# Start-up and tail rescheduling: tensor-engine warm-up, later weight loads, finer steps for one unit, and layer-1 closing statistics taken inside the residual add

A Trainium2 kernel in raw Bass, reviewed for correctness before it was run.

## The reference

~~~python
import numpy as np
import jax
import jax.numpy as jnp
def _softmax(x, axis=-1):
    return jax.nn.softmax(x, axis=axis)
def _gelu(x):
    return jax.nn.gelu(x, approximate=True)
def _silu(x):
    return jax.nn.silu(x)
def _sigmoid(x):
    return jax.nn.sigmoid(x)
def _layernorm(x, axis=-1, eps=1e-05):
    m = jnp.mean(x, axis=axis, keepdims=True)
    v = jnp.var(x, axis=axis, keepdims=True)
    return (x - m) / jnp.sqrt(v + eps)
def _scatter_add(tgt, idx, src, axis=0):
    return tgt.at[idx].add(src)
def _segment_sum(src, seg, n):
    return jax.ops.segment_sum(src, seg, n)
kernel_name = 'mk_cond_seq_d2_seqx_r4_04b5e0'
def setup_inputs(seed: int=0):
    np.random.seed(seed)
    _w = jnp.asarray
    def _rec_inputs():
        import jax
        import jax.numpy as jnp
        _rk = jax.random.key(seed)
        x = 7.22e-05 + 1 * jax.random.normal(jax.random.fold_in(_rk, 1), (2, 1024, 256), jnp.float32)
        _lenS = 1024 - jax.random.randint(jax.random.fold_in(_rk, 7), (2,), 0, max(1, 1024 // 4) + 1, jnp.int32)
        _lenS2 = 1024 - jax.random.randint(jax.random.fold_in(_rk, 8), (2,), 0, max(1, 1024 // 4) + 1, jnp.int32)
        cond_1024 = 0.00782532 + 1.00527 * jax.random.normal(jax.random.fold_in(_rk, 11), (2, 256), jnp.float32)
        _validS = jnp.arange(1024)[None, :] < _lenS[:, None]
        _validS2 = jnp.arange(1024)[None, :] < _lenS2[:, None]
        _causal = jnp.tril(jnp.ones((1024, 1024), dtype=bool))
        mask_BxS_bk1 = jnp.broadcast_to(_validS[:, :], (2, 1024))
        return (x, cond_1024, mask_BxS_bk1)
    x, cond_1024, mask_BxS_bk1 = _rec_inputs()
    def _L0_cond_setup():
        import jax, jax.numpy as jnp
        import numpy as np
        B, N, C = (8, 256, 256)
        H = 16
        HD = C // H
        MLP = 4 * C
        EPS = 1e-06
        def _layernorm(x):
            mu = jnp.mean(x, axis=-1, keepdims=True)
            var = jnp.mean((x - mu) ** 2, axis=-1, keepdims=True)
            return (x - mu) * jax.lax.rsqrt(var + EPS)
        def _modulate(x, shift, scale):
            return x * (1.0 + scale[:, None, :]) + shift[:, None, :]
        def _attention(x, padding_mask, qkv_w, qkv_b, proj_w, proj_b):
            b, n, cdim = x.shape
            qkv = x @ qkv_w.T + qkv_b
            qkv = qkv.reshape(b, n, 3, H, HD).transpose(2, 0, 3, 1, 4)
            q, k, v = (qkv[0], qkv[1], qkv[2])
            scale = HD ** (-0.5)
            attn = jnp.einsum('bhnd,bhmd->bhnm', q, k) * scale
            mask = padding_mask[:, None, :] & padding_mask[:, :, None]
            attn = jnp.where(mask[:, None, :, :], attn, -1000000000.0)
            attn = jax.nn.softmax(attn, axis=-1)
            out = jnp.einsum('bhnm,bhmd->bhnd', attn, v)
            out = out.transpose(0, 2, 1, 3).reshape(b, n, cdim)
            return out @ proj_w.T + proj_b
        key = jax.random.key(seed)
        ks = jax.random.split(key, 12)
        x = jax.random.normal(ks[0], (B, N, C), dtype=jnp.float32)
        c = jax.random.normal(ks[1], (B, C), dtype=jnp.float32)
        lengths = jax.random.randint(ks[2], (B,), N // 2, N + 1)
        padding_mask = jnp.arange(N)[None, :] < lengths[:, None]
        s = 0.02
        qkv_w = jax.random.normal(ks[3], (3 * C, C), dtype=jnp.float32) * s
        qkv_b = jnp.zeros((3 * C,), dtype=jnp.float32)
        proj_w = jax.random.normal(ks[4], (C, C), dtype=jnp.float32) * s
        proj_b = jnp.zeros((C,), dtype=jnp.float32)
        fc1_w = jax.random.normal(ks[5], (MLP, C), dtype=jnp.float32) * s
        fc1_b = jnp.zeros((MLP,), dtype=jnp.float32)
        fc2_w = jax.random.normal(ks[6], (C, MLP), dtype=jnp.float32) * s
        fc2_b = jnp.zeros((C,), dtype=jnp.float32)
        ada_w = jax.random.normal(ks[7], (6 * C, C), dtype=jnp.float32) * s
        ada_b = jnp.zeros((6 * C,), dtype=jnp.float32)
        return {'x': x, 'c': c, 'padding_mask': padding_mask, 'qkv_w': qkv_w, 'qkv_b': qkv_b, 'proj_w': proj_w, 'proj_b': proj_b, 'fc1_w': fc1_w, 'fc1_b': fc1_b, 'fc2_w': fc2_w, 'fc2_b': fc2_b, 'ada_w': ada_w, 'ada_b': ada_b}
    _L0_cond_all = _L0_cond_setup()
    _L0_cond_in = {k: v for k, v in _L0_cond_all.items() if k in ('qkv_w', 'qkv_b', 'proj_w', 'proj_b', 'fc1_w', 'fc1_b', 'fc2_w', 'fc2_b', 'ada_w', 'ada_b')}
    del _L0_cond_all
    def _L1_cond_setup():
        import jax, jax.numpy as jnp
        import numpy as np
        EPS = 1e-05
        def _sln(h, w, ln_g, ln_b, Wg, bg, Wb, bb):
            mu = jnp.mean(h, axis=-1, keepdims=True)
            var = jnp.mean((h - mu) ** 2, axis=-1, keepdims=True)
            ln = (h - mu) / jnp.sqrt(var + EPS) * ln_g + ln_b
            gamma = (w @ Wg.T + bg)[:, None, :]
            beta = (w @ Wb.T + bb)[:, None, :]
            return gamma * ln + beta
        key = jax.random.key(seed)
        ks = jax.random.split(key, 20)
        B, N, D = (4, 256, 256)
        F = 4 * D
        s = lambda fan: 1.0 / np.sqrt(fan)
        inp = {'hidden': jax.random.normal(ks[0], (B, N, D), jnp.float32), 'w': jax.random.normal(ks[1], (B, D), jnp.float32), 'ln_g': jnp.ones((D,), jnp.float32), 'ln_b': jnp.zeros((D,), jnp.float32), 'Wg': jax.random.normal(ks[2], (D, D), jnp.float32) * s(D), 'bg': jnp.zeros((D,), jnp.float32), 'Wb': jax.random.normal(ks[3], (D, D), jnp.float32) * s(D), 'bb': jnp.zeros((D,), jnp.float32), 'Wqkv': jax.random.normal(ks[4], (3 * D, D), jnp.float32) * s(D), 'bqkv': jnp.zeros((3 * D,), jnp.float32), 'Wp': jax.random.normal(ks[5], (D, D), jnp.float32) * s(D), 'bp': jnp.zeros((D,), jnp.float32), 'W1': jax.random.normal(ks[6], (F, D), jnp.float32) * s(D), 'b1': jnp.zeros((F,), jnp.float32), 'W2': jax.random.normal(ks[7], (D, F), jnp.float32) * s(F), 'b2': jnp.zeros((D,), jnp.float32), 'num_heads': 16}
        return inp
    _L1_cond_all = _L1_cond_setup()
    _L1_cond_in = {k: v for k, v in _L1_cond_all.items() if k in ('ln_g', 'ln_b', 'Wg', 'bg', 'Wb', 'bb', 'Wqkv', 'bqkv', 'Wp', 'bp', 'W1', 'b1', 'W2', 'b2')}
    del _L1_cond_all
    return {'x': x, 'cond_1024': cond_1024, 'mask_BxS_bk1': mask_BxS_bk1, 'L0_cond_qkv_w': _L0_cond_in['qkv_w'], 'L0_cond_qkv_b': _L0_cond_in['qkv_b'], 'L0_cond_proj_w': _L0_cond_in['proj_w'], 'L0_cond_proj_b': _L0_cond_in['proj_b'], 'L0_cond_fc1_w': _L0_cond_in['fc1_w'], 'L0_cond_fc1_b': _L0_cond_in['fc1_b'], 'L0_cond_fc2_w': _L0_cond_in['fc2_w'], 'L0_cond_fc2_b': _L0_cond_in['fc2_b'], 'L0_cond_ada_w': _L0_cond_in['ada_w'], 'L0_cond_ada_b': _L0_cond_in['ada_b'], 'L1_cond_ln_g': _L1_cond_in['ln_g'], 'L1_cond_ln_b': _L1_cond_in['ln_b'], 'L1_cond_Wg': _L1_cond_in['Wg'], 'L1_cond_bg': _L1_cond_in['bg'], 'L1_cond_Wb': _L1_cond_in['Wb'], 'L1_cond_bb': _L1_cond_in['bb'], 'L1_cond_Wqkv': _L1_cond_in['Wqkv'], 'L1_cond_bqkv': _L1_cond_in['bqkv'], 'L1_cond_Wp': _L1_cond_in['Wp'], 'L1_cond_bp': _L1_cond_in['bp'], 'L1_cond_W1': _L1_cond_in['W1'], 'L1_cond_b1': _L1_cond_in['b1'], 'L1_cond_W2': _L1_cond_in['W2'], 'L1_cond_b2': _L1_cond_in['b2']}
def reference(x, cond_1024, mask_BxS_bk1, L0_cond_qkv_w, L0_cond_qkv_b, L0_cond_proj_w, L0_cond_proj_b, L0_cond_fc1_w, L0_cond_fc1_b, L0_cond_fc2_w, L0_cond_fc2_b, L0_cond_ada_w, L0_cond_ada_b, L1_cond_ln_g, L1_cond_ln_b, L1_cond_Wg, L1_cond_bg, L1_cond_Wb, L1_cond_bb, L1_cond_Wqkv, L1_cond_bqkv, L1_cond_Wp, L1_cond_bp, L1_cond_W1, L1_cond_b1, L1_cond_W2, L1_cond_b2):
    import jax
    import jax.numpy as jnp
    def _L0_cond_ref(x, c, padding_mask, qkv_w, qkv_b, proj_w, proj_b, fc1_w, fc1_b, fc2_w, fc2_b, ada_w, ada_b):
        import jax, jax.numpy as jnp
        import numpy as np
        B, N, C = (8, 256, 256)
        H = 16
        HD = C // H
        MLP = 4 * C
        EPS = 1e-06
        def _layernorm(x):
            mu = jnp.mean(x, axis=-1, keepdims=True)
            var = jnp.mean((x - mu) ** 2, axis=-1, keepdims=True)
            return (x - mu) * jax.lax.rsqrt(var + EPS)
        def _modulate(x, shift, scale):
            return x * (1.0 + scale[:, None, :]) + shift[:, None, :]
        def _attention(x, padding_mask, qkv_w, qkv_b, proj_w, proj_b):
            b, n, cdim = x.shape
            qkv = x @ qkv_w.T + qkv_b
            qkv = qkv.reshape(b, n, 3, H, HD).transpose(2, 0, 3, 1, 4)
            q, k, v = (qkv[0], qkv[1], qkv[2])
            scale = HD ** (-0.5)
            attn = jnp.einsum('bhnd,bhmd->bhnm', q, k) * scale
            mask = padding_mask[:, None, :] & padding_mask[:, :, None]
            attn = jnp.where(mask[:, None, :, :], attn, -1000000000.0)
            attn = jax.nn.softmax(attn, axis=-1)
            out = jnp.einsum('bhnm,bhmd->bhnd', attn, v)
            out = out.transpose(0, 2, 1, 3).reshape(b, n, cdim)
            return out @ proj_w.T + proj_b
        mod = jax.nn.silu(c) @ ada_w.T + ada_b
        shift_msa, scale_msa, gate_msa, shift_mlp, scale_mlp, gate_mlp = jnp.split(mod, 6, axis=1)
        h = _modulate(_layernorm(x), shift_msa, scale_msa)
        x = x + gate_msa[:, None, :] * _attention(h, padding_mask, qkv_w, qkv_b, proj_w, proj_b)
        h = _modulate(_layernorm(x), shift_mlp, scale_mlp)
        h = jax.nn.gelu(h @ fc1_w.T + fc1_b, approximate=True) @ fc2_w.T + fc2_b
        x = x + gate_mlp[:, None, :] * h
        return x
    def _L1_cond_ref(hidden, w, ln_g, ln_b, Wg, bg, Wb, bb, Wqkv, bqkv, Wp, bp, W1, b1, W2, b2, num_heads):
        import jax, jax.numpy as jnp
        import numpy as np
        EPS = 1e-05
        def _sln(h, w, ln_g, ln_b, Wg, bg, Wb, bb):
            mu = jnp.mean(h, axis=-1, keepdims=True)
            var = jnp.mean((h - mu) ** 2, axis=-1, keepdims=True)
            ln = (h - mu) / jnp.sqrt(var + EPS) * ln_g + ln_b
            gamma = (w @ Wg.T + bg)[:, None, :]
            beta = (w @ Wb.T + bb)[:, None, :]
            return gamma * ln + beta
        B, N, D = hidden.shape
        hd = D // num_heads
        h = _sln(hidden, w, ln_g, ln_b, Wg, bg, Wb, bb)
        qkv = (h @ Wqkv.T + bqkv).reshape(B, N, num_heads, hd, 3)
        q = jnp.moveaxis(qkv[..., 0], 2, 1)
        k = jnp.moveaxis(qkv[..., 1], 2, 1)
        v = jnp.moveaxis(qkv[..., 2], 2, 1)
        energy = jnp.einsum('bhqd,bhkd->bhqk', q, k)
        att = jax.nn.softmax(energy, axis=-1) / D ** 0.5
        out = jnp.einsum('bhqk,bhkd->bhqd', att, v)
        out = jnp.moveaxis(out, 1, 2).reshape(B, N, D)
        out = out @ Wp.T + bp
        h1 = out + hidden
        h2 = _sln(h1, w, ln_g, ln_b, Wg, bg, Wb, bb)
        return h2 + h1
    x = _L0_cond_ref(x, cond_1024, mask_BxS_bk1, L0_cond_qkv_w, L0_cond_qkv_b, L0_cond_proj_w, L0_cond_proj_b, L0_cond_fc1_w, L0_cond_fc1_b, L0_cond_fc2_w, L0_cond_fc2_b, L0_cond_ada_w, L0_cond_ada_b)
    x = _L1_cond_ref(x, cond_1024, L1_cond_ln_g, L1_cond_ln_b, L1_cond_Wg, L1_cond_bg, L1_cond_Wb, L1_cond_bb, L1_cond_Wqkv, L1_cond_bqkv, L1_cond_Wp, L1_cond_bp, L1_cond_W1, L1_cond_b1, L1_cond_W2, L1_cond_b2, 16)
    return x
_drawn_inputs = setup_inputs
def setup_inputs(seed=0):
    import zlib
    import numpy as np
    out = dict(_drawn_inputs(seed))
    spreads = {'L0_cond_qkv_b': (0.0, 0.8),
     'L0_cond_proj_b': (0.0, 0.368),
     'L0_cond_fc1_b': (0.0, 0.8),
     'L0_cond_fc2_b': (0.0, 0.493),
     'L0_cond_ada_b': (0.0, 0.518),
     'L1_cond_ln_g': (1.0, 0.2),
     'L1_cond_ln_b': (0.0, 0.338),
     'L1_cond_bg': (0.0, 0.351),
     'L1_cond_bb': (0.0, 0.352),
     'L1_cond_bqkv': (0.0, 2.0),
     'L1_cond_bp': (0.0, 0.377),
     'L1_cond_b1': (0.0, 0.1),
     'L1_cond_b2': (0.0, 0.1)}
    factors = {'L0_cond_qkv_w': 8.0, 'L0_cond_proj_w': 8.0, 'L0_cond_fc1_w': 2.688, 'L1_cond_Wqkv': 2.963}
    for name, (base, spread) in spreads.items():
        noise = np.random.default_rng([zlib.crc32(name.encode()), seed]).standard_normal(out[name].shape)
        drawn = base * np.exp(spread * noise) if base else spread * noise
        out[name] = jnp.asarray(drawn.astype(out[name].dtype))
    for name, factor in factors.items():
        out[name] = (out[name] * factor).astype(out[name].dtype)
    return out
~~~

## The kernel before

This version passed the check below.

Parts that the change does not touch are left out, as marked.

~~~python
import math
from contextlib import ExitStack
import concourse.bass as bass
from concourse import mybir
ALU = mybir.AluOpType
ACT = mybir.ActivationFunctionType
AX = mybir.AxisListType
F32 = mybir.dt.float32
BF16 = mybir.dt.bfloat16
U8 = mybir.dt.uint8
P = 128
B, N, C = 2, 1024, 256
H, HD = 16, 16
MLP = 4 * C
TT = N // P
CC = C // P
HG = 4
GROUPS = H // HG
QW = 512
QH = N // QW
TQ = QW // P
KT = N // P
ITEMS = GROUPS * QH
STEPS = ITEMS * KT
FC = MLP // P
TB = 4
BW = N // TB
LAYERS = 2
UNITS = LAYERS * B
EPS = (1e-6, 1e-5)
GELU_SCALE = (2.0 / math.pi) ** 0.5
GELU_CUBE = 0.044715
MASKED = -float(2 ** 30)
BLOCKS = (3, 2, 1)
ROW_MASK = sum(BLOCKS) * HD
ROW_MAX = ROW_MASK + 1
ROWS = ROW_MAX + 3
NA, NM, NJ = 2, 3, 2
LEAD = 12
VW = HD + 1
CW = 32
SLOTS = 3
COLS = dict(qk0=0, qk1=4, fc1=8, mod=16, lng=28, lnb=30)
NCOLS = 32
ROWV = ("v0", "v1", "proj0", "proj1", "fc2", "gate_msa", "gate_mlp", "gamma", "beta", "ln_g", "ln_b")
def schedule():
    plan = []
    def norm(u, k):
        return [[("stats", u, k, th)] for th in range(2)] + [
            x for th in range(2) for x in ([("xn", u, k, th)], [("lnT", u, k, th, cc) for cc in range(CC)])]
    def qk(u, j):
        return [("qk", u, j), ("qk", u, j + 4)]
    def after(u):
        def half(th):
            t = 4 * th
            return [[("opT", u, th, cc) for cc in range(CC)], [("proj", u, t), ("proj", u, t + 1)],
                    [("proj", u, t + 2), ("proj", u, t + 3)]]
        if u >= B:
            return [x for th in range(2) for x in (
                *half(th), [("stats", u, 1, th)], [("fin", u, 4 * th), ("fin", u, 4 * th + 1)],
                [("fin", u, 4 * th + 2), ("fin", u, 4 * th + 3)])]
        stats0, stats1, xn0, lnT0, xn1, lnT1 = norm(u, 1)
        a0, a1 = half(0), half(1)
        steps = [*a0, stats0 + a1[0], a1[1], xn0 + a1[2], lnT0 + [("bias_in", u, 1, 0)] + stats1]
        for tb in range(TB):
            f = [("fc1", u, tb, k) for k in range(4)]
            g = [("tanh", u, tb, k) for k in range(4)]
            o = [("gelu", u, tb, k) for k in range(4)]
            steps += [[f[0]], [g[0], f[1]], [o[0], g[1]], [f[2], o[1]], [g[2], f[3]], [o[2], g[3]], [o[3]],
                      [("fc2", u, tb, 0), ("fc2", u, tb, 1)]]
        n = len(steps) - 8 * TB
        steps[n + 1] += xn1 + [("bias_in", u, 1, 1)]
        steps[n + 2] += lnT1
        return steps
    def maxima(step, k):
        u, i, m = step // STEPS, step // KT % ITEMS, 4 * (step % KT) + k
        if u >= UNITS:
            return []
        return [("smax", u, i, m)] + ([("neg", u, i)] if m == 4 * KT - 1 else [])
    def max_rows(step):
        u, i = step // STEPS, step // KT % ITEMS
        return [("mrow", u, i)] if step % KT == KT - 1 and 0 <= u < UNITS else []
    stats0, stats1, xn0, lnT0, xn1, lnT1 = norm(0, 0)
    plan += [*stats0, ("silu",), *stats1, *xn0, ("mod", 0), *lnT0, ("quarter",), *xn1, *lnT1, ("mask",)]
    plan += [*qk(0, 0), *qk(0, 1), ("load", 0, 0), ("load", 0, 1)]
    stats0, stats1, xn0, lnT0, xn1, lnT1 = norm(1, 0)
    plan += [*qk(0, 2), *stats0, *[("v", 0, t) for t in range(4)], *qk(0, 3), *stats1, *[("v", 0, t) for t in range(4, TT)]]
    plan += [*xn0, ("load", 0, 2)]
    side = [lnT0, xn1, [("qk", 1, 0)], lnT1, [("qk", 1, 4)], [("mod", 1)]]
    rows = [[("rows", b, k)] for b in range(B) for k in range(2)]
    for j in (1, 5, 2, 6, 3, 7):
        side += [[("qk", 1, j)], rows.pop(0) if rows else []]
    for step in range(LEAD):
        for k in range(4):
            plan += maxima(step, k)
            if k % 2:
                plan += side.pop(0) if side else []
        plan += max_rows(step - 2)
    for steps in side:
        plan += steps
    for u in range(UNITS):
        last = u == UNITS - 1
        side = [[], []] + (after(u - 1) if u > 0 else [])
        if u == 0:
            side += [[("rows", b, k)] for b in range(B) for k in (2, 3)]
            side += [[("bias_in", b, 0, th)] for b in range(B) for th in range(2)]
        if 0 < u < UNITS - 1:
            stats0, stats1, xn0, lnT0, xn1, lnT1 = norm(u + 1, 0)
            side[-5] += stats0
            side[-3] += xn0
            side[-2] += lnT0
            side += [stats1 + qk(u + 1, 0), xn1, lnT1, qk(u + 1, 1), [], qk(u + 1, 2), [], qk(u + 1, 3)]
            side += [[("bias_in", u + 1, 0, th)] for th in range(2)]
        if last:
            end = after(u)
            side += [[]] * (7 * KT + 2 - len(side)) + end[:6]
        for i in range(ITEMS):
            for s in range(KT):
                step = u * STEPS + i * KT + s + LEAD
                extra = list(side.pop(0)) if side else []
                if i == ITEMS - 1 and s > 0 and not last:
                    extra.append(("v", u + 1, s - 1))
                if i == 0 and s == 0 and u > 0:
                    extra.append(("v", u, KT - 1))
                if s == 1 and u * ITEMS + i > 0:
                    extra.append(("oT", *divmod(u * ITEMS + i - 1, ITEMS)))
                extra += max_rows(step - 2)
                st = [("st", u, i, s, k) for k in range(4)]
                sm = [maxima(step, k) for k in range(4)]
                early, late = extra[:-2], extra[-2:]
                plan += [st[0], *sm[0], st[1], *sm[1], *early, *sm[2], st[2], *sm[3], st[3], *late]
                if u + i + s > 0:
                    n = u * STEPS + i * KT + s - 1
# ... lines 134 to 161 left out
def build(nc, x, cT, mask, adaT, WgT, WbT, qkvT0, qkvT1, projT0, projT1, fc1T, fc2T, cols, rows, out):
# ... lines 163 to 175 left out
    scratch = nc.dram_tensor("qk_parts", (2, 2, 3, C, N), BF16, kind="Internal").ap()
    mask_rows = nc.dram_tensor("mask_rows", (3, 2, N), BF16, kind="Internal").ap()
    with ExitStack() as ctx:
        def sb(name, shape, dt=F32):
            return ctx.enter_context(nc.sbuf_tensor(name, shape, dt))
        def bank(name):
            return ctx.enter_context(nc.psum_tensor(name, [P, 512], F32))
        def sem(name):
            return ctx.enter_context(nc.semaphore(name))
# ... lines 185 to 233 left out
        A = [bank(f"A{i}") for i in range(NA)]
        acc = bank("acc")
        M = [bank(f"M{i}") for i in range(NM)]
        J = [bank(f"J{i}") for i in range(NJ)]
# ... lines 238 to 283 left out
        late = counts[("st", UNITS - 1, *divmod(STEPS - LEAD, KT), 0)]
        st_banks = {n: A[(n - 1) % NA] if n < late else (A + M)[(n - late) % (NA + NM)] for n in range(1, HG * STEPS * UNITS + 1)}
        def st_before(n):
            return next((m for m in range(n - 1, max(0, n - 9), -1) if st_banks[m] is st_banks[n]), None)
        def slot(u, g):
            return (u * GROUPS + g) % SLOTS
        def kind(u):
            return u if u < B else 2
        def new_mask(u, g):
            n = u * GROUPS + g
            return n < SLOTS or kind((n - SLOTS) // GROUPS) != kind(u)
        def loads(u, g):
            n = u * GROUPS + g
            before = loads(*divmod(n - SLOTS, GROUPS)) if n >= SLOTS else 0
            return before + 2 * len(BLOCKS) + (2 if new_mask(u, g) else 0)
        def item(u, i):
            return u * ITEMS + i
        def wait_bank(eng, e):
            n = jobs[e][0]
            if n >= NJ:
                _, w, c = jobs[order[n - NJ]]
                eng.wait_ge(job_out[w], c)
            return J[n % NJ]
        def job_ready(eng, e):
            eng.wait_ge(job_full, jobs[e][0] + 1)
            return J[jobs[e][0] % NJ]
        def job_taken(eng, e):
            _, w, c = jobs[e]
            eng.wait_ge(job_out[w], c)
        @block.sync
        def _(sp):
            def load_x(b, th):
                sp.dma_start(xs[:, b * TT + 4 * th:b * TT + 4 * th + 4, :],
                             x[b, th * 512:(th + 1) * 512].rearrange("(t p) c -> p t c", p=P)).then_inc(s_x[b][th], 16)
            load_x(0, 0)
            load_x(0, 1)
            ada = adaT.rearrange("(k p) n -> p k n", p=P)
            sp.dma_start(wada[:, :, 0:2 * C], ada[:, :, 0:2 * C]).then_inc(s_ada[0], 16)
            sp.dma_start(wqkv[0][:, :, :], qkvT0.rearrange("(k p) n -> p k n", p=P)).then_inc(s_w["qkv0"], 16)
            sp.dma_start(wada[:, :, 2 * C:6 * C], ada[:, :, 2 * C:6 * C]).then_inc(s_ada[1], 16)
            sp.dma_start(wg, WgT.rearrange("(k p) n -> p k n", p=P)).then_inc(s_ada[1], 16)
            sp.dma_start(wb, WbT.rearrange("(k p) n -> p k n", p=P)).then_inc(s_ada[1], 16)
            load_x(1, 0)
            load_x(1, 1)
            for name, dst, src in (("proj0", wproj[0], projT0), ("fc1", wfc1, fc1T), ("fc2", wfc2, fc2T),
                                   ("qkv1", wqkv[1], qkvT1), ("proj1", wproj[1], projT1)):
                sp.dma_start(dst[:, :, :], src.rearrange("(k p) n -> p k n", p=P)).then_inc(s_w[name], 16)
            def store_parts(u, j):
                n = counts[("qk", u, j)]
                sp.wait_ge(parts_done[(n - 1) % 2], (n + 1) // 2)
                if u >= 2 and j == 0:
                    for g in range(GROUPS):
                        sp.wait_ge(loaded[slot(u - 2, g)], 16 * loads(u - 2, g))
                side, cc, th = j // 4, j // 2 % 2, j % 2
                dst = scratch[u % 2, side, :, cc * P:(cc + 1) * P, th * 512:(th + 1) * 512]
                sp.dma_start(dst.rearrange("r c n -> c r n"), parts[:, (n - 1) % 2, :, :]).then_inc(stored[(n - 1) % 2], 16)
            def load_group(u, g):
                s = slot(u, g)
                jn = counts[("qk", u, 5 if g < 2 else 7)]
                for k in range(2):
                    sp.wait_ge(stored[k], 16 * (jn // 2))
                n = u * GROUPS + g
                if n == 0:
                    sp.wait_ge(s_mrows, 16)
                if n < SLOTS:
                    sp.wait_ge(s_ones[n], 1)
                if n >= SLOTS:
                    pu, pg = divmod(n - SLOTS, GROUPS)
                    sp.wait_ge(st_full, counts[("st", pu, 2 * pg + 1, 7, 3)])
                    sp.wait_ge(mx_full, counts[("smax", pu, 2 * pg + 1, 31)])
                group = slice(g * HG * HD, (g + 1) * HG * HD)
                r0 = 0
                for r, w in enumerate(BLOCKS):
                    q = scratch[u % 2, 0, r:r + 1, group, :].rearrange("r (d h) n -> d r (h n)", d=HD)
                    k = scratch[u % 2, 1, 0:w, group, :].rearrange("r (d h) n -> d r (h n)", d=HD)
                    for dst, src in ((qs[s], q.to_broadcast([HD, w, HG * N])), (ks[s], k)):
                        sp.dma_start(dst[r0:r0 + w * HD, :, :].rearrange("p h n -> p (h n)"), src).then_inc(loaded[s], 16)
                    r0 += w * HD
                if new_mask(u, g):
                    m = kind(u)
                    for side, dst in enumerate((qs[s], ks[s])):
                        sp.dma_start(dst[ROW_MASK:ROW_MASK + 1, :, :],
                                     mask_rows[m:m + 1, side:side + 1, :].to_broadcast([1, HG, N])).then_inc(loaded[s], 16)
            def put_max(u, i):
                e = ("mrow", u, i)
                job_taken(sp, e)
                s, qh = slot(u, i // 2), i % 2
                k = item(u, i) % 2
                for part in range(3):
                    sp.dma_start(qs[s][ROW_MAX + part:ROW_MAX + part + 1, :, qh * QW:(qh + 1) * QW],
                                 mrow[part * HG:(part + 1) * HG, k, :]).then_inc(mrow_in[k], 16)
            sp.wait_ge(s_mask, 1)
            sp.dma_start(mask_rows, mk).then_inc(s_mrows, 16)
            for e in plan:
                if e[0] == "qk":
                    store_parts(e[1], e[2])
                elif e[0] == "mrow":
                    put_max(e[1], e[2])
                elif e[0] == "fin":
                    _, u, t = e
                    sp.wait_ge(fin_x, counts[e])
                    sp.dma_start(out[u % B, t * P:(t + 1) * P, :], xn[:, t % 4, :]).then_inc(s_out[t % 4], 16)
                elif e[0] == "load":
                    load_group(e[1], e[2])
            for k in range(4):
                sp.wait_ge(s_out[k], 16 * B * TT // 4)
        @block.tensor
        def _(pe):
            def mod(part):
                if part == 0:
                    pe.wait_ge(s_dve0, 1)
                pe.wait_ge(s_ada[part], (16, 48)[part])
                bank_ = wait_bank(pe, ("mod", part))
                chunks = ([(wada, sc, m) for m in (0, 1, 2, 3)],
                          [(wada, sc, m) for m in (6, 7, 8, 9)] + [(wg, cs, 0), (wg, cs, 1), (wb, cs, 0), (wb, cs, 1)])[part]
                for n, (w, v, m) in enumerate(chunks):
                    for k in range(CC):
                        mm = pe.matmul(bank_[:, n * B:(n + 1) * B], w[:, k, m * P:(m + 1) * P], v[:, k, :],
                                       start=(k == 0), stop=(k == CC - 1))
                mm.then_inc(job_full, 1)
            def rows_(b, n):
                bank_ = wait_bank(pe, ("rows", b, n))
                pe.wait_ge(s_dve0, 2)
                w, v = ((wada[:, :, 2 * C:3 * C], scB), (wada[:, :, 5 * C:6 * C], scB), (wg, cB), (wb, cB))[n]
                for k in range(CC):
                    mm = pe.matmul(bank_[:, 0:C], v[:, k, b, :], w[:, k, :], start=(k == 0), stop=(k == CC - 1))
                mm.then_inc(job_full, 1)
            def lnT(e):
                _, u, k, th, cc = e
                bank_ = wait_bank(pe, e)
                pe.wait_ge(xn_done, 4 * counts[("xn", u, k, th)])
                for t in range(4):
                    mm = pe.transpose(bank_[:, t * P:(t + 1) * P], xn[:, t, cc * P:(cc + 1) * P], idf[:, :])
                mm.then_inc(job_full, 1)
            def qk(e):
                _, u, j = e
                side, cc, th = j // 4, j // 2 % 2, j % 2
                bank_ = wait_bank(pe, e)
                pe.wait_ge(s_w[f"qkv{u // B}"], 16)
                job_taken(pe, ("lnT", u, 0, th, CC - 1))
                for k in range(CC):
                    mm = pe.matmul(bank_[:, :], wqkv[u // B][:, k, side * C + cc * P:side * C + (cc + 1) * P],
                                   hT[:, k, th * 512:(th + 1) * 512], start=(k == 0), stop=(k == CC - 1))
                mm.then_inc(job_full, 1)
# ... lines 428 to 434 left out
            def smax(e):
# ... lines 436 to 443 left out
                pe.matmul(M[(n - 1) % NM][:, :], qs[s][0:ROW_MAX, h, q0:q0 + P], ks[s][0:ROW_MAX, h, kh * 512:(kh + 1) * 512],
                          start=True, stop=True).then_inc(mx_full, 1)
            def mrow_(e):
                bank_ = wait_bank(pe, e)
# ... lines 448 to 454 left out
            def st(e):
# ... lines 456 to 463 left out
                if n == late:
                    pe.wait_ge(mx_out, 4 * STEPS * UNITS)
                pe.matmul(st_banks[n][:, :], ks[sl][0:ROWS, h, s * P:(s + 1) * P], qs[sl][0:ROWS, h, q0:q0 + QW],
                          start=True, stop=True).then_inc(st_full, 1)
            def pv(e):
                _, u, i, s = e
# ... lines 470 to 482 left out
            def oT_(e):
# ... lines 484 to 488 left out
                mm.then_inc(job_full, 1)
            def opT(e):
                _, u, th, cc = e
                bank_ = wait_bank(pe, e)
                job_taken(pe, ("oT", u, ITEMS - 2 + th))
                for t in range(4):
                    mm = pe.transpose(bank_[:, t * P:(t + 1) * P], otok[:, 4 * th + t, cc * P:(cc + 1) * P], idf[:, :])
                mm.then_inc(job_full, 1)
            def proj(e):
                _, u, t = e
                bank_ = wait_bank(pe, e)
                pe.wait_ge(s_w[f"proj{u // B}"], 16)
                job_taken(pe, ("opT", u, t // 4, CC - 1))
                for k in range(CC):
                    mm = pe.matmul(bank_[:, 0:C], oT[:, k, t * P:(t + 1) * P], wproj[u // B][:, k, :],
                                   start=(k == 0), stop=(k == CC - 1))
                mm.then_inc(job_full, 1)
            def fc1(e):
                _, u, tb, f2 = e
                bank_ = wait_bank(pe, e)
                pe.wait_ge(s_w["fc1"], 16)
                job_taken(pe, ("lnT", u, 1, tb // 2, CC - 1))
                for f in range(2):
                    for k in range(CC):
                        c0 = (2 * f2 + f) * P
                        mm = pe.matmul(bank_[:, f * BW:(f + 1) * BW], wfc1[:, k, c0:c0 + P], hT[:, k, tb * BW:(tb + 1) * BW],
                                       start=(k == 0), stop=(k == CC - 1))
                mm.then_inc(job_full, 1)
            def fc2(e):
                _, u, tb, t = e
                bank_ = wait_bank(pe, e)
                pe.wait_ge(s_w["fc2"], 16)
                pe.wait_ge(gelu_done, counts[("gelu", u, tb, FC // 2 - 1)])
                for f in range(FC):
                    mm = pe.matmul(bank_[:, 0:C], ge[:, f, t * P:(t + 1) * P], wfc2[:, f, :], start=(f == 0), stop=(f == FC - 1))
                mm.then_inc(job_full, 1)
            pe.wait_ge(s_id, 2)
            does = dict(lnT=lnT, qk=qk, v=v, smax=smax, mrow=mrow_, st=st, pv=pv, oT=oT_, opT=opT, proj=proj, fc1=fc1, fc2=fc2)
            for e in plan:
                if e[0] == "mod":
                    mod(e[1])
                elif e[0] == "rows":
                    rows_(e[1], e[2])
                elif e[0] in does:
                    does[e[0]](e)
        @block.scalar
        def _(act):
            act.dma_start(cs[:, :, :], cT.rearrange("(k p) b -> p k b", p=P)).then_inc(s_cond, 16)
            act.dma_start(col[:, :], cols).then_inc(s_cond, 16)
            act.dma_start(mk8, mask).then_inc(s_small, 16)
            act.dma_start(m8, mask.rearrange("(o b) n -> o b n", o=1).to_broadcast([P, B, N])).then_inc(s_small, 16)
            act.wait_ge(s_cond, 32)
            act.activation(sig[:, 0, :, :], cs[:, :, :], ACT.Exp, scale=-1.0).then_inc(s_act0, 1)
            act.dma_start(row[:, :, :], rows.rearrange("(o r) c -> o r c", o=1).to_broadcast([P, len(ROWV), C])).then_inc(s_row, 16)
            def lnT(e):
                _, u, k, th, cc = e
                if u == 0:
                    act.wait_ge(s_modc, k + 1)
                if u < B:
                    a, b_ = modc[:, 4 * k + 2 + cc, u % B:u % B + 1], modc[:, 4 * k + cc, u % B:u % B + 1]
                else:
                    a, b_ = l1c[:, cc, u % B:u % B + 1], l1c[:, 2 + cc, u % B:u % B + 1]
                bank_ = job_ready(act, e)
                act.activation(hT[:, cc, th * 512:(th + 1) * 512], bank_[:, :], ACT.Identity, bias=b_, scale=a).then_inc(job_act, 1)
            def qk(e):
                _, u, j = e
                n = counts[e]
                side, cc = j // 4, j // 2 % 2
                c0 = COLS[f"qk{u // B}"] + 2 * side + cc
                bank_ = job_ready(act, e)
                if n > 2:
# ... lines 560 to 575 left out
            def evac(e):
# ... lines 577 to 580 left out
                act.activation(oraw[:, n % 2, :], acc[:, :], ACT.Identity).then_inc(acc_out, 1)
            def opT(e):
                _, u, th, cc = e
                bank_ = job_ready(act, e)
                act.activation(oT[:, cc, th * 512:(th + 1) * 512], bank_[:, :], ACT.Identity).then_inc(job_act, 1)
            def fc1(e):
                _, u, tb, f2 = e
                bank_ = job_ready(act, e)
                if u == 0 and tb == 0 and f2 == 0:
                    act.wait_ge(s_rows, 1)
                if tb > 0:
                    act.wait_ge(job_full, jobs[("fc2", u, tb - 1, 1)][0] + 1)
                n = counts[e]
                if n > 2:
# ... lines 595 to 612 left out
        def _(dve):
            own = [0]
            def link(ins):
                own[0] += 1
                ins.then_inc(dve_self, 1)
                dve.wait_ge(dve_self, own[0])
            R = {n: row[:, k, :] for k, n in enumerate(ROWV)}
# ... lines 620 to 634 left out
            def mod(part):
# ... lines 636 to 638 left out
                bias = col[:, COLS["mod"] + m.start:COLS["mod"] + m.stop].rearrange("p (n o) -> p n o", o=1).to_broadcast([P, w, B])
                dve.tensor_tensor(modc[:, m, :], bank_[:, 0:w * B].rearrange("p (n b) -> p n b", b=B), bias, ALU.add).then_inc(job_dve, 1)
                dve.wait_ge(job_dve, jobs[("mod", part)][2])
                i = dve.tensor_scalar(modc[:, 4 * part + 2:4 * part + 4, :], modc[:, 4 * part + 2:4 * part + 4, :], 1.0, None, ALU.add)
                if part == 0:
                    i.then_inc(s_modc, 1)
                else:
                    for cc in range(CC):
                        g, b_ = (col[:, COLS[n] + cc:COLS[n] + cc + 1] for n in ("lng", "lnb"))
                        dve.tensor_scalar(l1c[:, cc, :], modc[:, 8 + cc, :], g, None, ALU.mult)
                        link(dve.tensor_scalar(l1c[:, 2 + cc, :], modc[:, 8 + cc, :], b_, None, ALU.mult))
                    dve.tensor_tensor(l1c[:, 2:4, :], l1c[:, 2:4, :], modc[:, 10:12, :], ALU.add).then_inc(s_modc, 1)
            def rows_(b, n):
                e = ("rows", b, n)
                bank_ = job_ready(dve, e)
                dve.wait_ge(s_row, 16)
                name = ("gate_msa", "gate_mlp", "gamma", "beta")[n]
                dve.tensor_tensor(gate[:, b, n, :], bank_[:, 0:C], R[name], ALU.add).then_inc(job_dve, 1)
                dve.wait_ge(job_dve, jobs[e][2])
                if n < 2:
                    link(dve.tensor_tensor(gbias[:, b, n, :], gate[:, b, n, :], R[("proj0", "fc2")[n]], ALU.mult))
                if n == 1:
                    link(dve.tensor_scalar(gate[:, b, n, :], gate[:, b, n, :], 0.5, None, ALU.mult))
                if n == 3:
                    link(dve.tensor_tensor(tmp[:, 0, :], gate[:, b, 2, :], R["ln_b"], ALU.mult))
                    link(dve.tensor_tensor(gate[:, b, 3, :], gate[:, b, 3, :], tmp[:, 0, :], ALU.add))
                    i = dve.tensor_tensor(gate[:, b, 2, :], gate[:, b, 2, :], R["ln_g"], ALU.mult)
                    link(i)
                    if b == B - 1:
                        dve.memset(rec[:, :, :, :], 0.0).then_inc(s_rows, 1)
            def stats(e):
                _, u, k, th = e
                b = u % B
                if k == 0 and u < B:
                    dve.wait_ge(s_x[b][th], 16)
                for t in range(4 * th, 4 * th + 4):
                    i = dve.bn_stats(stat[:, t, :], xs[:, b * TT + t, :])
                link(i)
                for t in range(4 * th, 4 * th + 4):
                    i = dve.bn_aggr(mv[:, t, :], stat[:, t, :])
                i.then_inc(stats_done, 1)
                dve.wait_ge(stats_done, counts[e])
            def xn_(e):
                _, u, k, th = e
                dve.wait_ge(rstd_done, counts[("stats", u, k, th)])
                n = counts[e]
                if n > 1:
                    prev = [p for p in plan[:plan.index(e)] if p[0] == "lnT"][-1]
                    dve.wait_ge(job_full, jobs[prev][0] + 1)
                if th == 0 and (before := sum(p[0] == "fin" for p in plan[:plan.index(e)])):
                    for k4 in range(4):
                        dve.wait_ge(s_out[k4], 16 * before // 4)
                for t in range(4):
                    tt = 4 * th + t
                    dve.tensor_scalar(xn[:, t, :], xs[:, (u % B) * TT + tt, :], mv[:, tt, 0:1], rstd[:, 1, tt:tt + 1],
                                      ALU.subtract, ALU.mult).then_inc(xn_done, 1)
            def qk(e):
                _, u, j = e
                n = counts[e]
                cc, th = j // 2 % 2, j % 2
                c0 = COLS["qk0"] + cc
                bank_ = job_ready(dve, e)
                if n > 2:
                    dve.wait_ge(parts_done[(n - 1) % 2], (n - 1) // 2)
                dve.scalar_tensor_tensor(out=qf[:, (n - 1) % 2, :], in0=bank_[:, :], scalar=col[:, c0:c0 + 1],
                                         in1=vq[:, u, th * 512:(th + 1) * 512], op0=ALU.add, op1=ALU.mult).then_inc(job_dve, 1)
            def split(e):
                n = counts[e]
# ... lines 707 to 710 left out
                f = qf[:, k, :]
                link(dve.tensor_scalar(parts[:, k, 0, :], f, 1.0, 0.0, ALU.mult, ALU.add))
                link(dve.tensor_tensor(f, f, parts[:, k, 0, :], ALU.subtract))
                link(dve.tensor_scalar(parts[:, k, 1, :], f, 1.0, 0.0, ALU.mult, ALU.add))
                dve.tensor_tensor(parts[:, k, 2, :], f, parts[:, k, 1, :], ALU.subtract).then_inc(parts_done[k], 1)
            def v(e):
# ... lines 717 to 722 left out
                dve.tensor_tensor(va[:, t, :, 0:HD], bank_[:, 0:C].rearrange("p (h d) -> p h d", h=H),
                                  R[f"v{u // B}"].rearrange("p (h d) -> p h d", h=H), ALU.add).then_inc(job_dve, 1)
            def smax(e):
                _, u, i, m = e
# ... lines 727 to 729 left out
            def neg(e):
                k = item(e[1], e[2])
                dve.wait_ge(mx_out, counts[("smax", e[1], e[2], 31)])
                if k >= 2:
                    dve.wait_ge(mpart_done, k - 1)
                dve.tensor_reduce(negm[:, k % 2, :], mx[:, k % 2, :, :], AX.X, ALU.max, negate=True).then_inc(neg_done, 1)
                dve.wait_ge(neg_done, k + 1)
            def oT_(e):
# ... lines 738 to 741 left out
                r = rec[:, k % 2, :, :]
                link(dve.reciprocal(r, o[:, :, :, HD]))
                if u >= B:
                    link(dve.tensor_scalar(r, r, float(C) ** -0.5, None, ALU.mult))
                g, qh = i // 2, i % 2
                if i < 2 and u > 0:
                    dve.wait_ge(job_full, jobs[("opT", u - 1, i, CC - 1)][0] + 1)
                dst = otok[:, qh * TQ:(qh + 1) * TQ, g * HG * HD:(g + 1) * HG * HD].rearrange("p t (h d) -> p t h d", h=HG)
                dve.tensor_tensor(dst, o[:, :, :, 0:HD], r.rearrange("p t (h o) -> p t h o", o=1).to_broadcast([P, TQ, HG, HD]),
                                  ALU.mult).then_inc(job_dve, 1)
            def residual(e, t, k):
                u = e[1]
                bank_ = job_ready(dve, e)
                xt = xs[:, (u % B) * TT + t, :]
                if t % 4 == 0:
                    dve.wait_ge(biased, counts[("bias_in", u, k, t // 4)])
                if u < B:
                    link(dve.tensor_tensor(tmp[:, t % 2, :], bank_[:, 0:C], gate[:, u % B, k, :], ALU.mult))
                    dve.tensor_tensor(xt, tmp[:, t % 2, :], xt, ALU.add).then_inc(job_dve, 1)
                else:
                    dve.tensor_tensor(xt, bank_[:, 0:C], xt, ALU.add).then_inc(job_dve, 1)
                if t % 4 == 3:
                    dve.wait_ge(job_dve, jobs[e][2])
            def gelu(e):
                _, u, tb, f2 = e
                n = counts[e]
                dve.wait_ge(tanh_done, n)
                y = ge[:, 2 * f2:2 * f2 + 2, :]
                dve.scalar_tensor_tensor(out=y, in0=gi[:, (n - 1) % 2, :, :], scalar=1.0, in1=y, op0=ALU.add,
                                         op1=ALU.mult).then_inc(gelu_done, 1)
            def fin(e):
                _, u, t = e
                b = u % B
                k = t % 4
                n = counts[e]
                if n > 4:
                    dve.wait_ge(s_out[k], 16 * ((n - 1) // 4))
                    dve.wait_ge(fin_x, n - 4)
                link(dve.scalar_tensor_tensor(out=xn[:, k, :], in0=xs[:, b * TT + t, :], scalar=mv[:, t, 0:1], in1=gate[:, b, 2, :],
                                              op0=ALU.subtract, op1=ALU.mult))
                if t % 4 == 0:
                    dve.wait_ge(rstd_done, counts[("stats", u, 1, t // 4)])
                dve.wait_ge(x_beta, (u - B) * TT + t + 1)
                dve.scalar_tensor_tensor(out=xn[:, k, :], in0=xn[:, k, :], scalar=rstd[:, 1, t:t + 1], in1=ge[:, t, :],
                                         op0=ALU.mult, op1=ALU.add).then_inc(fin_x, 1)
            first = dict(silu=silu, quarter=quarter, mask=mask_)
            does = dict(stats=stats, xn=xn_, v=v, smax=smax, neg=neg, oT=oT_, fin=fin, gelu=gelu)
            for e in plan:
                if e[0] == "mod":
                    mod(e[1])
                elif e[0] == "rows":
                    rows_(e[1], e[2])
                elif e[0] == "proj":
                    residual(e, e[2], 0)
                elif e[0] == "fc2":
                    residual(e, 2 * e[2] + e[3], 1)
                elif e[0] == "qk":
                    if taker(e) == "dve":
                        qk(e)
                    if splitter(e) == "dve":
                        split(e)
                elif e[0] in does:
                    does[e[0]](e)
                elif e[0] in first:
                    first[e[0]]()
        @block.gpsimd
        def _(pool):
            own = [0]
            def link(ins):
                own[0] += 1
                ins.then_inc(pool_self, 1)
# ... lines 813 to 816 left out
            pool.wait_ge(s_id, 1)
            pool.tensor_copy(idb[:, :], idf[:, :]).then_inc(s_id, 1)
            pool.wait_ge(s_id, 2)
            pool.memset(power[:, :], -0.5).then_inc(s_const, 1)
# ... lines 821 to 827 left out
            def ones():
                pool.wait_ge(rstd_done, counts[("stats", 0, 0, 1)])
                for s in range(1, SLOTS):
                    pool.memset(ks[s][ROW_MASK:ROWS, :, :], 1.0).then_inc(s_ones[s], 1)
                    pool.wait_ge(s_ones[s], 1)
            link(pool.memset(va[:, :, :, HD:VW], 1.0))
            def stats(e):
                _, u, k, th = e
                ts = slice(4 * th, 4 * th + 4)
                pool.wait_ge(stats_done, counts[e])
                pool.wait_ge(s_const, 1)
                readers = [p for p in plan[:plan.index(e)] if p[0] == "fin" and p[2] // 4 == th or p[0] == "xn" and p[3] == th]
# ... lines 840 to 844 left out
                pool.tensor_tensor(rstd[:, 1, ts], rstd[:, 0, ts], power[:, ts], ALU.pow).then_inc(rstd_done, 1)
            def proj(e):
                _, u, t = e
                job_taken(pool, e)
                if u > B:
                    pool.wait_ge(fin_x, counts[("fin", u - 1, t)])
                pool.tensor_tensor(ge[:, t, :], xs[:, (u % B) * TT + t, :], gate[:, u % B, 3, :], ALU.add).then_inc(x_beta, 1)
            def split(e):
                n = counts[e]
# ... lines 854 to 862 left out
            def neg(e):
# ... lines 864 to 866 left out
                if n >= 2:
                    pool.wait_ge(job_full, jobs[("mrow", *divmod(n - 2, ITEMS))][0] + 1)
                f = negm[:, k, :]
                link(pool.tensor_scalar(mpart[:, k, 0, :], f, 1.0, 0.0, ALU.mult, ALU.add))
# ... lines 871 to 873 left out
            def bias_in(e):
# ... lines 875 to 882 left out
                i.then_inc(biased, 1)
            def fc1(e):
                _, u, tb, f2 = e
                n = counts[e]
# ... lines 887 to 900 left out
def kernel(**inputs):
# ... lines 902 to 930 left out
    args = [nc.dram_tensor(n, v.shape, mybir.dt.from_np(v.dtype), kind="ExternalInput").ap() for n, v in arrays.items()]
    args.append(nc.dram_tensor("out_0", (B, N, C), F32, kind="ExternalOutput").ap())
# ... lines 933 to 936 left out
~~~

## The change

The change aims to shorten the start and the last unit of the fused two-layer kernel. Fifty identity matmuls keep the tensor engine busy before real work arrives. The large weight loads and the second group load move behind the loads that the first attention steps need. In the last unit, the previous unit's projection, statistics and output events are spread one per step, and the layer-1 closing `bn_stats`/`bn_aggr` are taken tile by tile as each residual tile is written.

~~~diff
--- before.py
+++ after.py
@@ -36,8 +36,9 @@
 ROW_MAX = ROW_MASK + 1
 ROWS = ROW_MAX + 3
 NA, NM, NJ = 2, 3, 2
 LEAD = 12
+WARM = 50
 VW = HD + 1
 CW = 32
 SLOTS = 3
 COLS = dict(qk0=0, qk1=4, fc1=8, mod=16, lng=28, lnb=30)
@@ -51,15 +52,14 @@
     def qk(u, j):
         return [("qk", u, j), ("qk", u, j + 4)]
     def after(u):
         def half(th):
-            t = 4 * th
-            return [[("opT", u, th, cc) for cc in range(CC)], [("proj", u, t), ("proj", u, t + 1)],
-                    [("proj", u, t + 2), ("proj", u, t + 3)]]
+            return [[("opT", u, th, cc) for cc in range(CC)]] + pairs("proj", th)
+        def pairs(kind, th):
+            return [[(kind, u, t), (kind, u, t + 1)] for t in (4 * th, 4 * th + 2)]
         if u >= B:
-            return [x for th in range(2) for x in (
-                *half(th), [("stats", u, 1, th)], [("fin", u, 4 * th), ("fin", u, 4 * th + 1)],
-                [("fin", u, 4 * th + 2), ("fin", u, 4 * th + 3)])]
+            steps = [x for th in range(2) for x in (*half(th), [("stats", u, 1, th)], *pairs("fin", th))]
+            return steps if u == UNITS - 1 else [[e] for x in steps for e in x]
         stats0, stats1, xn0, lnT0, xn1, lnT1 = norm(u, 1)
         a0, a1 = half(0), half(1)
         steps = [*a0, stats0 + a1[0], a1[1], xn0 + a1[2], lnT0 + [("bias_in", u, 1, 0)] + stats1]
         for tb in range(TB):
@@ -81,12 +81,12 @@
         u, i = step // STEPS, step // KT % ITEMS
         return [("mrow", u, i)] if step % KT == KT - 1 and 0 <= u < UNITS else []
     stats0, stats1, xn0, lnT0, xn1, lnT1 = norm(0, 0)
     plan += [*stats0, ("silu",), *stats1, *xn0, ("mod", 0), *lnT0, ("quarter",), *xn1, *lnT1, ("mask",)]
-    plan += [*qk(0, 0), *qk(0, 1), ("load", 0, 0), ("load", 0, 1)]
+    plan += [*qk(0, 0), *qk(0, 1), ("load", 0, 0)]
     stats0, stats1, xn0, lnT0, xn1, lnT1 = norm(1, 0)
-    plan += [*qk(0, 2), *stats0, *[("v", 0, t) for t in range(4)], *qk(0, 3), *stats1, *[("v", 0, t) for t in range(4, TT)]]
-    plan += [*xn0, ("load", 0, 2)]
+    plan += [*qk(0, 2), *stats0, *[("v", 0, t) for t in range(4)], *stats1, *qk(0, 3), *[("v", 0, t) for t in range(4, TT)]]
+    plan += [*xn0, ("load", 0, 1), ("load", 0, 2), ("weights",)]
     side = [lnT0, xn1, [("qk", 1, 0)], lnT1, [("qk", 1, 4)], [("mod", 1)]]
     rows = [[("rows", b, k)] for b in range(B) for k in range(2)]
     for j in (1, 5, 2, 6, 3, 7):
         side += [[("qk", 1, j)], rows.pop(0) if rows else []]
@@ -324,11 +324,12 @@
             sp.dma_start(wg, WgT.rearrange("(k p) n -> p k n", p=P)).then_inc(s_ada[1], 16)
             sp.dma_start(wb, WbT.rearrange("(k p) n -> p k n", p=P)).then_inc(s_ada[1], 16)
             load_x(1, 0)
             load_x(1, 1)
-            for name, dst, src in (("proj0", wproj[0], projT0), ("fc1", wfc1, fc1T), ("fc2", wfc2, fc2T),
-                                   ("qkv1", wqkv[1], qkvT1), ("proj1", wproj[1], projT1)):
-                sp.dma_start(dst[:, :, :], src.rearrange("(k p) n -> p k n", p=P)).then_inc(s_w[name], 16)
+            def load_weights():
+                for name, dst, src in (("proj0", wproj[0], projT0), ("fc1", wfc1, fc1T), ("fc2", wfc2, fc2T),
+                                       ("qkv1", wqkv[1], qkvT1), ("proj1", wproj[1], projT1)):
+                    sp.dma_start(dst[:, :, :], src.rearrange("(k p) n -> p k n", p=P)).then_inc(s_w[name], 16)
             def store_parts(u, j):
                 n = counts[("qk", u, j)]
                 sp.wait_ge(parts_done[(n - 1) % 2], (n + 1) // 2)
                 if u >= 2 and j == 0:
@@ -384,8 +385,10 @@
                     sp.wait_ge(fin_x, counts[e])
                     sp.dma_start(out[u % B, t * P:(t + 1) * P, :], xn[:, t % 4, :]).then_inc(s_out[t % 4], 16)
                 elif e[0] == "load":
                     load_group(e[1], e[2])
+                elif e[0] == "weights":
+                    load_weights()
             for k in range(4):
                 sp.wait_ge(s_out[k], 16 * B * TT // 4)
         @block.tensor
         def _(pe):
@@ -522,8 +525,10 @@
                 for f in range(FC):
                     mm = pe.matmul(bank_[:, 0:C], ge[:, f, t * P:(t + 1) * P], wfc2[:, f, :], start=(f == 0), stop=(f == FC - 1))
                 mm.then_inc(job_full, 1)
             pe.wait_ge(s_id, 2)
+            for _ in range(WARM):
+                pe.matmul(M[0][:, 0:P], idb[:, :], idb[:, :], start=True, stop=True)
             does = dict(lnT=lnT, qk=qk, v=v, smax=smax, mrow=mrow_, st=st, pv=pv, oT=oT_, opT=opT, proj=proj, fc1=fc1, fc2=fc2)
             for e in plan:
                 if e[0] == "mod":
                     mod(e[1])
@@ -668,8 +673,10 @@
                         dve.memset(rec[:, :, :, :], 0.0).then_inc(s_rows, 1)
             def stats(e):
                 _, u, k, th = e
                 b = u % B
+                if k == 1 and u >= B:
+                    return
                 if k == 0 and u < B:
                     dve.wait_ge(s_x[b][th], 16)
                 for t in range(4 * th, 4 * th + 4):
                     i = dve.bn_stats(stat[:, t, :], xs[:, b * TT + t, :])
@@ -759,8 +766,15 @@
                     link(dve.tensor_tensor(tmp[:, t % 2, :], bank_[:, 0:C], gate[:, u % B, k, :], ALU.mult))
                     dve.tensor_tensor(xt, tmp[:, t % 2, :], xt, ALU.add).then_inc(job_dve, 1)
                 else:
                     dve.tensor_tensor(xt, bank_[:, 0:C], xt, ALU.add).then_inc(job_dve, 1)
+                    dve.wait_ge(job_dve, jobs[e][2])
+                    link(dve.bn_stats(stat[:, t, :], xt))
+                    i = dve.bn_aggr(mv[:, t, :], stat[:, t, :])
+                    if t % 4 == 3:
+                        n = counts[("stats", u, 1, t // 4)]
+                        i.then_inc(stats_done, 1)
+                        dve.wait_ge(stats_done, n)
                 if t % 4 == 3:
                     dve.wait_ge(job_dve, jobs[e][2])
             def gelu(e):
                 _, u, tb, f2 = e
~~~

## The check

The check is the build for the chip, then a run in the instruction-level simulator with its race detector on. The run must end, and the outputs must be finite and agree with the reference within bounds. The ways it can end:

A. it passes
B. a data race: two accesses to the same memory (SBUF, PSUM or DRAM) that nothing orders, a PSUM bank conflict among them
C. a semaphore race: a wait that different increments can meet, or an increment or clear that is not ordered with a wait and can change what the wait sees
D. deadlock or hang: instructions wait on each other for ever, whether the build finds the cycle, the simulator stops, or the run times out
E. NaN or inf turns up in an output or on the way
F. wrong values: finite, but they differ from the reference by more than the check allows
G. a read of memory that was never written or still holds another tile's data, or an access out of bounds
H. the build refuses the kernel: no space, an operand or instruction that the hardware rules do not allow, or a check of the builder such as low-precision accumulation
I. the chip stops the program with an error

## The review, before the run

**Statistics moved into `residual` (least trusted place).** For `u >= B`, `stats` with `k == 1` returns at once on the vector engine, and `residual` does the work.
- `bn_stats` reads `xt` after `dve.wait_ge(job_dve, jobs[e][2])`, so the add has landed. `link` completes `bn_stats` before `bn_aggr` reads `stat[:, t, :]`. The Trainium skill's VectorE page says a same-engine read-after-write needs such a wait; both are present.
- Only the `t % 4 == 3` aggregate increments `stats_done`. The old code also signalled only the last of four in-order aggregates, so the wait covers the same four tiles.
- The count `n` is the one taken from the plan for the stats event, but the increment now comes at the earlier `proj` event. It would be wrong if another stats event lay between. Unit 2's `after` runs in unit 3. `norm(3, 0)` ran in unit 2, and the last unit adds no norm. The order stays (2,1,0), (2,1,1), (3,1,0), (3,1,1), so every count matches.
- GpSimd still computes `rstd` at the stats event, behind `pool.wait_ge(stats_done, counts[e])`.

**Reuse of `mv` and `stat`.** The writes come earlier than before.
- For `proj(2, t)`, the last GpSimd read of `mv` was for `stats(3,0,th)`. The vector engine waited for it through `rstd_done` in `xn_` during unit 2.
- For `proj(3, t)`, the last GpSimd read was for `stats(2,1,th)`, which `fin` awaits at `t % 4 == 0`. All of unit 2's `fin` events come first.
- `proj(u, 4..7)` touches only tiles 4 to 7, and `fin(u, 0..3)` precedes it. `xs` is only read by GpSimd's `ge` addition, so the two reads do not conflict.

**Flattened steps.** `after(2)` gives 2 × (2+4+1+4) = 22 steps, and with two blanks the side list has 24, below the 58 that padding needs.
- The order-sensitive wait is in `oT_`: for `i < 2` it waits for `opT(u-1, i, CC-1)`. `oT(3,0)` is at step 9 and its `opT(2,0,1)` at step 3. `oT(3,1)` is at step 17 and its `opT(2,1,1)` at step 14. Both producers come first in the plan, so there is no cycle.
- `opT(2,1)` needs `oT(2,7)`, emitted at step 1; it runs at step 13.
- `after(3)` keeps 12 steps, so `end[:6]` still splits at the half.
- `half` and `pairs` build the same lists as before for `u < B`.

**Prologue order.** Swapping `stats1` with `qk(0, 3)` leaves the job order unchanged, since stats uses no J bank.
- `load(0,1)` waits for `stored` at 16 × (4//2) = 32, a level that `load(0,0)` already established on the same queue.
- Its channels 64–127 are in `cc = 0`. The later stores `j` = 2, 3, 6, 7 write `cc = 1`, so scratch regions are disjoint.
- `s_ones[1]` is still awaited.

**Weights.** `("weights",)` is reached after `load(0,2)`, whose waits need none of those weights. `proj`, `fc1`, `fc2` and `qk` each wait on their `s_w`. Nothing reads the buffers earlier. Other visible dispatchers ignore the new event.

**Warm-up.** `pe.wait_ge(s_id, 2)` precedes the 50 matmuls, so `idb` is written. They fill 128 columns of `M[0]`; the first consumer waits on `mx_full` from a later `smax` with `start=True`, which rewrites all 512. The skill's TensorE page says matmuls complete in program order, so the overwrite is ordered. No other visible engine use touches `M[0]` before `mx_full`.

**Numerics.** The statistics use the same instructions on the same rows; the warm-up result is never read.

The remaining doubt is in the hidden dispatch and tail code, which sees one new event name and the same counts.

A 0.91, B 0.03, C 0.01, D 0.02, E 0.003, F 0.012, G 0.005, H 0.008, I 0.002

Forecast: A

## The result

The version passed the check.

## Which parts matter

Each of these was run through the same check:

- the change without its part at lines 526 to 526 (from `does = dict(lnT=lnT, qk=qk, v=v, smax=smax, mrow=mrow_, st=st, pv=pv, `) of the kernel before: passed the check
- the change without its part at lines 672 to 763 (from `if k == 0 and u < B:`) of the kernel before: passed the check

## Why

The version passed, so this part sets out what keeps its riskiest places in order.

**Statistics inside `residual`.** For units 2 and 3 the old path is closed by `if k == 1 and u >= B:` followed by `return`, so `stats_done` still rises once per statistics event.
- The increment now comes at the projection of tiles 3 and 7. `dve.wait_ge(job_dve, jobs[e][2])` lands the residual add before `bn_stats` reads `xt`, and `link(dve.bn_stats(stat[:, t, :], xt))` lands the statistics before `bn_aggr` reads them.
- The signal is on the fourth aggregate only, in an in-order queue, as in the old loop.
- The order of these events is (2,1,0), (2,1,1), (3,1,0), (3,1,1), with no other `stats` event between an increment and its old place. `norm(3, 0)` is finished in unit 2, while `after(2)` runs in unit 3. Each count taken from the plan therefore still names the same half.

A slip here could have been quiet on a chip. Without the early return, `stats_done` would rise twice per half, and GpSimd's wait for a later half could pass before that half's `mv` was written (not run).

**Earlier writes of `mv`.** GpSimd reads `mv` to make `rstd`.
- Before `proj(2, t)` overwrites it, the vector engine has passed `dve.wait_ge(rstd_done, counts[("stats", u, k, th)])` in `xn_` for unit 3.
- Before `proj(3, t)`, it has passed the `rstd_done` wait in `fin` for unit 2.
- Within a unit, `fin` of tiles 0 to 3 precedes `proj` of tiles 4 to 7, and the tiles differ.

**One event per step.** `after(2)` becomes 2 × (2 + 4 + 1 + 4) = 22 steps behind two empty ones.
- `opT(2,0,1)` falls at step 3 and `oT(3,0)` at step 9. `opT(2,1,1)` falls at step 14 and `oT(3,1)` at step 17.
- `oT_` waits for `jobs[("opT", u - 1, i, CC - 1)]`, so the producer stands first in code order both times.
- The second margin is three steps. Had the spread put `opT(2,1,1)` after `oT(3,1)`, the vector engine would have waited for a transpose whose J bank comes later in job order, and that could have closed a cycle (not run).

**The later load.** `("load", 0, 1)` now follows four more stores that increment the same two `stored` semaphores. Its wait is for 16 × (4 // 2) = 32. Taken alone, with four stores on each semaphore, that level could be reached by parts of different stores; a wait on `stored` before a half of `parts` is rewritten, which would stand in the omitted `split` lines, would also exclude this. `("load", 0, 0)` waits for the same 32 on the same queue before those stores are issued, and that closes the question. Moving both loads would have removed this guard (not run).

**Weights and warm-up.** The weight loads wait for nothing themselves, and their readers wait on `s_w[...]`, as `proj`, `fc1`, `fc2` and `qk` show. The 50 matmuls follow `pe.wait_ge(s_id, 2)` and write only `M[0]`. The first `smax` writes all of that bank with `start=True` on the same engine, before any `mx_full` count releases a reader.

**What the part runs decide.** The change passes without the warm-up, and it passes without the moved statistics. Neither part is needed for the rest to pass, and neither hides a fault in the rest that this check can see. The reordered prologue, the weight move and the one-event steps were run only together. No run broke any of these guards, so the consequences named above come from reading. Parts of the `smax` bodies and the GpSimd reader waits are among the omitted lines.

## On a chip

A simulator pass does not show whether the warm-up pays. The Trainium skill's TensorE page describes a free-running activity window of about 3.4 µs and a return to half clock after an idle window, so a wait between the 50 matmuls and the first real work could lose the gain. Nothing shown measures that gap or any time on a chip.

## The review in hindsight

The forecast was right. The step that decided it was the count argument for `stats_done`: the review saw that the increment moved ahead of the plan event whose count it uses, then listed the events between and found none.

Two other steps carried weight. It placed `opT` and `oT` by step number, 3 before 9 and 14 before 17. It also saw that 32 is "a level that `load(0,0)` already established on the same queue". That remark could have been fuller: it did not say that the four later stores share these semaphores, which is why the earlier wait matters to the argument.

The weight it left on the omitted dispatch and tail code was fair, since those lines could not be read.

## What to carry to other kernels

When an increment moves to an earlier event but keeps its count, list every other increment of that semaphore between the old and new places; any found there changes which event a count names. When work is spread over more steps, number the steps and check that every producer still precedes its waiter in code order, or that waiting for a later one closes no cycle. When a DMA wait moves behind further DMAs on the same semaphore, look for an earlier wait for the same level that stands before those DMAs on their issuing queue. The Trainium skill's DMA page explains that increments from two transfers in flight can together meet a wait.
